# A change to a kernel

A Trainium2 kernel in raw Bass for eight cores. Each change is traced through the code before it is run; then its result is given, and at the end why.

## The inputs

From the reference program:

~~~python
kernel_name = 'mk_seq_preln_d1_jaxref_1024_a62dc0'
~~~

The reference program's inputs, by name, type and shape, before any split over the cores:

~~~text
L0_attn_x: float32 [8, 2048, 1024]
L0_attn_W_charge: float32 [1, 1024]
L0_attn_b_charge: float32 [1]
L0_attn_W_shell: float32 [64, 1024]
L0_attn_b_shell: float32 [64]
L0_attn_omega: float32 [32, 64]
L0_attn_rff_bias: float32 [32]
L0_attn_W_combine: float32 [64, 320]
L0_attn_W_v: float32 [1024, 1024]
L0_attn_b_v: float32 [1024]
L0_attn_W_out: float32 [1024, 1024]
L0_attn_b_out: float32 [1024]
L0_attn_log_temp: float32 []
L0_ffn_gate_w: float32 [16, 1024]
L0_ffn_expert_bias: float32 [16]
L0_ffn_w1: float32 [16, 512, 1024]
L0_ffn_b1: float32 [16, 512]
L0_ffn_w2: float32 [16, 1024, 512]
L0_ffn_b2: float32 [16, 1024]
L0_ffn_w3: float32 [16, 512, 1024]
L0_ffn_b3: float32 [16, 512]
L0_ffn_sw1: float32 [1024, 1024]
L0_ffn_sb1: float32 [1024]
L0_ffn_sw2: float32 [1024, 1024]
L0_ffn_sb2: float32 [1024]
L0_ffn_sw3: float32 [1024, 1024]
L0_ffn_sb3: float32 [1024]
~~~

## The kernel

This version passes the check below. Parts that the changes do not touch are left out, as marked.

~~~python
import math
import numpy as np
import ml_dtypes
import concourse.bass as bass
import concourse.mybir as mybir
from concourse.bass_utils import run_bass_kernel_spmd
F32 = mybir.dt.float32
BF16 = mybir.dt.bfloat16
AF = mybir.ActivationFunctionType
ALU = mybir.AluOpType
AX = mybir.AxisListType
I32 = mybir.dt.int32
N = 2048
D = 1024
NTT = 16
NDC = 8
DFF = 512
NE = 16
# ... lines 19 to 24 left out
PI_LO = float(np.nextafter(np.float32(np.pi), np.float32(0.0)))
DECAY = 0.03
BIGC = 12582912.0
CONSTVALS = [1e-5, 1.0, math.pi / 2, -0.5, -1.0, 0.5, 0.0, 0.1, BIGC, -BIGC, 0.0, 0.0]
# ... lines 29 to 31 left out
def column_of(table):
    at, out = 0, {}
    for nm, n in table:
        out[nm] = slice(at, at + n)
# ... lines 36 to 42 left out
    "w13": [NE * 128, 8192], "w2": [NE * 128, 4096],
    "sw13": [2, 128, 8192], "sw2": [128, 8192],
}
SB = 320
TB = 256
NOV = (2 * N - 1) // TB
NBLK = NE + NOV
NTILE = 3 * NE + 2 * NOV
NSLOT = NTILE * 128
OVER = NE * 384
PRECAST = (1, 3, 5, 7)
UNUSED = 4.0 * N
ROUTE_ROW = [
    ("rev", [16.0 - x for x in range(NE)]),
    ("base", [384.0 * x for x in range(NE)]),
    ("dcon", [float(OVER - SB) - 384.0 * x for x in range(NE)]),
# ... lines 59 to 64 stand in the diff
    def __init__(self, sem, known):
        self.sem = sem
        self.known = known
        self.at = {}
        self.n = 0
    def tick(self, *name):
        self.n += 1
        self.at[name] = self.n
        return self.sem, 1
    def of(self, *name):
        return self.sem, self.known.get(name, 1)
    def last(self):
        return self.sem, max(self.n, 1)
def program(known):
    nc = bass.Bass("TRN2", target_bir_lowering=False)
    x_in = nc.dram_tensor("x_in", [N, D], F32, kind="ExternalInput").ap()
    out = nc.dram_tensor("out", [N, D], F32, kind="ExternalOutput").ap()
    W = {k: nc.dram_tensor(k, shp, F32, kind="ExternalInput").ap() for k, shp in WEIGHT_SHAPES.items()}
    w13_bf = nc.dram_tensor("w13_bf", [max(1, len(PRECAST)), 128, 8192], BF16, kind="Internal").ap()
    w2_bf = nc.dram_tensor("w2_bf", [max(1, len(PRECAST)), 128, 4096], BF16, kind="Internal").ap()
    hs_dr = nc.dram_tensor("hs_dr", [2, 128, 8192], BF16, kind="Internal").ap()
# ... lines 86 to 92 stand in the diff
    cv = np.tile(np.array(CONSTVALS, np.float32)[None, :], (128, 1))
    cvals_d = nc.inline_tensor(cv, "c_cvals").ap()
# ... lines 95 to 105 stand in the diff
    A = nc.alloc_sbuf_tensor
    xres = A("xres", [128, NTT * D], F32)
    fmA = A("fmA", [128, NDC * N], BF16)
    fmB = A("fmB", [128, NTT * D], BF16)
    warena = A("warena", [128, 20480], BF16)
    hbuf = A("hbuf", [128, 8192], BF16)
    scr8 = A("scr8", [128, 2048], F32)
    pPT = A("pPT", [128, 2048], BF16)
    stage = [A("stage0", [128, 1024], BF16), A("stage1", [128, 1024], BF16)]
    s1a = A("s1a", [128, 512], F32)
    s1c = A("s1c", [128, 512], F32)
    idbf = A("idbf", [128, 128], BF16)
    idf = A("idf", [128, 128], F32)
    cmask = A("cmask", [128, 128], BF16)
    ones1 = A("ones1", [128, 128], BF16)
    cols = A("cols", [128, 16], F32)
# ... lines 122 to 136 left out
    gstat = scr8[:, 768:832]
    mask1, mask2, rtmp = s1c[:, 256:512], scr8[:, 0:256], scr8[:, 256:512]
    gval = scr8[:, 832:864]
    slots_f = scr8[:, 864:896]
    excol = scr8[:, 896:912]
    rcnt = scr8[:, 912:928]
    rsum = scr8[:, 928:944]
    rdel = scr8[:, 944:960]
    rpos, rtot, rinc, rslot = (scr8[:, 1024 + i * 256: 1280 + i * 256] for i in range(4))
    thr_cmp = s1a[:, 0:112]
    ex_cmp = s1a[:, 0:240]
    amask = scr8[:, 1792:1920].bitcast(BF16)
    keepf = hbuf[:, 6144:8192].bitcast(F32)
    keepi = hbuf[:, 6144:8192].bitcast(I32)
    NR = sum(len(v) for _, v in ROUTE_ROW)
    rc, at0 = {}, 0
    for nm, v in ROUTE_ROW:
# ... lines 154 to 171 stand in the diff
    xg = [(stage[0][:, :], stage[1][:, :], pPT[:, 0:1024]), (pPT[:, 1024:2048], hbuf[:, 3840:4864])]
    xT = [hbuf[:, 0:2560], fmB[:, 12288:14336]]
    hT = [hbuf[:, 2560:3840], fmB[:, 14336:15360]]
    bsil = [s1a[:, 0:SB], s1c[:, 0:SB], hbuf[:, 4864:5504].bitcast(F32), hbuf[:, 5504:6144].bitcast(F32)]
    W13 = [warena[:, 8192:16384], fmA[:, 0:8192]]
    W2 = [warena[:, 16384:20480], fmA[:, 8192:12288]]
    W13o, W2o = fmB[:, 0:8192], fmB[:, 8192:12288]
    SW2 = warena[:, 8192:16384]
    SHARED_AT = (8192, 0)
    ybuf = [warena[:, i * 2048:(i + 1) * 2048].bitcast(F32) for i in range(4)]
    yall = fmA[:, :].bitcast(F32)
    ssil = [hbuf[:, 4096:5120].bitcast(F32), hbuf[:, 5120:6144].bitcast(F32)]
    gatewT = scr8[:, 1024:2048].bitcast(BF16)
    brow0 = pPT[0:1, 0:1024]
    fmA_3d = fmA[:, :].rearrange("p (c t) -> p c t", t=N)
    P = nc.alloc_psum_tensor
# ... lines 188 to 195 left out
    psF = P("psF", [128, 512], F32)
# ... lines 197 to 201 left out
    def landed(name):
        if name not in sem:
            sem[name] = nc.alloc_semaphore("landed_" + name)
        return sem[name]
    def lnT(dc, c0, c1):
        return fmA[:, dc * N + c0: dc * N + c1]
# ... lines 208 to 222 left out
    def block_weights(b):
        x = b // 2
        return (W13[x % 2], W2[x % 2]) if b % 2 == 0 else (W13o, W2o)
    def weights_landed(kind, b):
        x = b // 2
        if b % 2:
            return landed(kind + "_over"), 16 * (x + 1)
        if x in PRECAST:
            return landed(f"{kind}_fetched"), 16 * (PRECAST.index(x) + 1)
        return landed(f"{kind}_cast{x % 2}"), 16 * (len([y for y in range(x % 2, x, 2) if y not in PRECAST]) + 1)
    def ybanks(ts):
        return (psC, psD) if ts % 2 == 0 else (psF, psH)
    wv_nat, wo_t = warena[:, 0:8192], warena[:, 8192:16384]
    wstage = fmB[:, 0:2 * NSMALL].bitcast(F32)
    wsq = fmB[:, 8192:9216]
    bout_row = fmB[0:1, 9216:10240]
    qexp_t, kexp_t = fmB[0:64, 4096:6144], fmB[0:64, 6144:8192]
    shn = [fmB[0:64, 10240 + c * 512: 10752 + c * 512] for c in range(4)]
# ... lines 241 to 245 left out
    kbuf = [pPT[:, 0:1024].bitcast(F32), pPT[:, 1024:2048].bitcast(F32)]
# ... lines 247 to 250 left out
    def wvo(dc):
        return fmB[:, 12288 + dc * 1024: 13312 + dc * 1024] if dc < 4 else warena[:, 12288 + dc * 1024: 13312 + dc * 1024]
    def vpp(kt):
        return fmB[:, kt * 1024:(kt + 1) * 1024] if kt < 12 else warena[:, kt * 1024 - 8192: kt * 1024 - 7168]
    def probsT(c, kt):
        at = (14336, 0, 8192, 0 if kt < 8 else 12288)[c] + kt * 512
        return warena[:, at:at + 512]
    ln2_ring = [stage[0][:, :], stage[1][:, :], pPT[:, 1024:2048]] + \
        [scr8[:, i * 512:(i + 1) * 512].bitcast(BF16) for i in range(4)]
    LN2_STORES = [32 * len(range(i, NTT, 7)) for i in range(7)]
    def ln_stage(ln, tt):
        return stage[tt % 2][:, :] if ln == 1 else ln2_ring[tt % 7]
# ... lines 263 to 265 left out
    for key in ([("w", i) for i in range(8)] + [("b", 0)] + [("v", i) for i in range(12)]
                + [k for i in range(4) for k in (("v", 12 + i), ("p", i))] + [("p", i) for i in range(4, NTT)]):
        pair_turn[key] = len(pair_turn)
    pair_key = list(pair_turn)
    def pair(*key):
        return (psC, psD) if pair_turn[key] % 2 == 0 else (psF, psH)
    def pair_freed(*key):
        kind, i = pair_key[pair_turn[key] - 2]
        return act.of("wvev1", i) if kind == "w" else dve.of("beff1") if kind == "b" else \
            act.of("vev1", i) if kind == "v" else dve.of("x1b", i)
    def rows_beside(tt):
        c, r = divmod(tt, 4)
        tiles = (r, 4 + r) if c == 0 else (8 + r,) if c == 1 else (12 + r,) if c == 2 else ()
        return [(qi, b) for qi in tiles for b in range(qi // 4 + 1)]
# ... lines 280 to 283 left out
    for tt in range(NTT):
# ... lines 285 to 294 left out
    for kt in range(NTT):
# ... lines 296 to 299 left out
    def score_freed(*key):
# ... lines 301 to 303 left out
        kind, a, b = score_key[n]
        return dve.of("rmx", a, b) if kind == "r" else act.of("exp", a, b) if kind == "t" else act.of("mxe", a)
# ... lines 306 to 313 left out
    def gpsimd_program(e):
        e.wait_ge(*dve.of("ones"))
        e.affine_select(idbf[:, :], ones1[:, :], [[1, 128]], ALU.is_equal, 0.0,
# ... lines 317 to 326 left out
        def expert_hidden(x):
            return W["w13"][x * 128:(x + 1) * 128, :]
        def expert_output(x):
            return W["w2"][x * 128:(x + 1) * 128, :]
        def cast_hidden(x):
            e.dma_start(out=pieces(W13[x % 2]), in_=pieces(expert_hidden(x))).then_inc(landed(f"w13_cast{x % 2}"), 16)
        def cast_output(x):
            e.dma_start(out=pieces(W2[x % 2]), in_=pieces(expert_output(x))).then_inc(landed(f"w2_cast{x % 2}"), 16)
        def cast_shared(half):
            at = SHARED_AT[half]
            e.dma_start(out=pieces(warena[:, at:at + 8192]), in_=pieces(W["sw13"][half])
                        ).then_inc(landed(f"sw13_{half}"), 16)
        for i, x in enumerate(PRECAST):
            e.dma_start(out=pieces(w13_bf[i]), in_=pieces(expert_hidden(x))).then_inc(landed(f"cw13_{x}"), 16)
            e.dma_start(out=pieces(w2_bf[i]), in_=pieces(expert_output(x))).then_inc(landed(f"cw2_{x}"), 16)
        e.wait_ge(*pe.of("pv", 11))
# ... lines 343 to 354 stand in the diff
            for i, n in enumerate(block_rows(b)):
                c = block_tile(b, i)
                e.indirect_dma_start(out=xg[b % 2][i][0:n, :], out_offset=None, in_=ln2_dr,
                                     in_offset=bass.IndirectOffsetOnAxis(ap=gidx[0:n, c:c + 1], axis=0),
                                     bounds_check=lim_x, oob_is_err=False).then_inc(landed(f"xg{b % 2}"), 16)
        def gather_hidden(j):
            e.indirect_dma_start(out=W13o, out_offset=None, in_=W["w13"],
                                 in_offset=bass.IndirectOffsetOnAxis(ap=widx[:, j:j + 1], axis=0),
                                 bounds_check=lim_x, oob_is_err=False).then_inc(landed("w13_over"), 16)
        def gather_output(j):
            e.indirect_dma_start(out=W2o, out_offset=None, in_=W["w2"],
                                 in_offset=bass.IndirectOffsetOnAxis(ap=widx[:, j:j + 1], axis=0),
                                 bounds_check=lim_x, oob_is_err=False).then_inc(landed("w2_over"), 16)
        def scatter_y(b, i):
            n, c, r = block_rows(b)[i], block_tile(b, i), out_turn[b, i] % 4
            e.wait_ge(*dve.of("yev", b, i))
            e.indirect_dma_start(out=y_dr,
                                 out_offset=bass.IndirectOffsetOnAxis(ap=sidx[0:n, c:c + 1], axis=0),
                                 in_=ybuf[r][0:n, :], in_offset=None,
# ... lines 374 to 401 stand in the diff
        for b in range(NBLK + 1):
            x = b // 2
            if b >= 1:
                scatter_y(b - 1, 0)
            if b % 2 == 0 and b + 3 < NBLK:
                e.wait_ge(*pe.of("btr", b + 1))
                gather_x(b + 3)
            if b >= 1:
                scatter_y(b - 1, 1)
            if b % 2 and b + 3 < NBLK:
                e.wait_ge(*pe.of("btr2", b + 1))
                gather_x(b + 3)
            if b % 2 and x + 1 < NOV:
                e.wait_ge(*pe.of("bh", b))
                gather_hidden(x + 1)
            if b % 2 == 0 and x + 2 < NE and x + 2 not in PRECAST:
                e.wait_ge(*pe.of("bh", b))
                cast_hidden(x + 2)
            if b == NBLK - 3:
                e.wait_ge(*pe.of("bh", b))
                e.dma_start(out=pieces(SW2), in_=pieces(W["sw2"])).then_inc(landed("sw2"), 16)
            if b % 2 and b >= 1:
                scatter_y(b - 1, 2)
            x = (b - 1) // 2
            if b >= 1 and (b - 1) % 2 and x + 1 < NOV:
                e.wait_ge(*pe.of("by", b - 1, 1))
                gather_output(x + 1)
            if b % 2 and x + 2 < NE and x + 2 not in PRECAST:
                e.wait_ge(*pe.of("by", b - 1, 2))
                cast_output(x + 2)
            if b == NBLK - 2:
# ... lines 433 to 438 stand in the diff
        e.dma_start(out=biasf[:, :], in_=W["biases"]).then_inc(landed("biases"), 16)
        e.dma_start(out=wstage, in_=W["small"]).then_inc(landed("small"), 16)
        for g in range(1, 8, 2):
            e.dma_start(out=xres[:, g * 2048:(g + 1) * 2048].rearrange("p (t d) -> p t d", d=D),
                        in_=x_in[g * 256:(g + 1) * 256, :].rearrange("(t p) d -> p t d", p=128)
# ... lines 444 to 453 stand in the diff
            e.dma_start(out=ln2_dr[tt * 128: tt * 128 + 64, :], in_=ln_stage(2, tt)[0:64, :]
                        ).then_inc(landed(f"ln2s{tt % 7}"), 16)
        def fetch_hidden(i, x):
            e.wait_ge(landed(f"cw13_{x}"), 16)
            if x >= 2:
                e.wait_ge(*pe.of("bh", 2 * (x - 2)))
            e.dma_start(out=W13[x % 2], in_=w13_bf[i]).then_inc(landed("w13_fetched"), 16)
        def fetch_output(i, x):
            e.wait_ge(landed(f"cw2_{x}"), 16)
            if x >= 2:
                e.wait_ge(*pe.of("by", 2 * (x - 2), 2))
            e.dma_start(out=W2[x % 2], in_=w2_bf[i]).then_inc(landed("w2_fetched"), 16)
# ... lines 466 to 479 stand in the diff
        e.wait_ge(*pe.of("by", NBLK - 2, 1))
        for half in range(2):
            e.dma_start(out=fmB[:, half * 8192:(half + 1) * 8192], in_=hs_dr[half]).then_inc(landed(f"hsr{half}"), 16)
        for r in range(4):
            e.wait_ge(landed(f"ysc{r}"), 16 * len(range(r, len(out_turn), 4)))
        for ts in range(NTT):
            r = ts % 4
            if ts >= 4:
                e.wait_ge(*dve.of("yadd2", ts - 4))
            e.dma_start(out=yall[:, r * 2048: r * 2048 + 1024], in_=y_dr[ts * 128:(ts + 1) * 128, :]
                        ).then_inc(landed(f"yt{r}"), 16)
            e.dma_start(out=yall[:, r * 2048 + 1024: r * 2048 + 2048], in_=y_dr[N + ts * 128: N + (ts + 1) * 128, :]
                        ).then_inc(landed(f"yt{r}"), 16)
        for r in range(4):
            e.wait_ge(landed(f"out{r}"), 16 * NTT // 4)
    def tensor_program(e):
# ... lines 496 to 500 left out
        def group2(pc, pd, lhs, rc, rd_, pre_c=(), pre_d=(), first=True, final=True):
# ... lines 502 to 506 left out
            for i, l in enumerate(lhs):
                opens = first and i == 0 and not pre_c
                closes = final and i == n - 1
                e.matmul(pc, l, rc[i], start=opens, stop=closes)
# ... lines 511 to 524 left out
        for s in range(20):
            if s < NTT:
# ... lines 527 to 538 left out
            if s % 4 == 3 and 7 <= s:
# ... lines 540 to 543 left out
                group(psF[0:64, :], [(ones_f[0:64, :], kbuf[c % 2][0:64, :])]).then_inc(*pe.tick("n2", c))
# ... lines 545 to 682 left out
        for qi in range(4, NTT):
# ... lines 684 to 686 left out
        for half in range(2):
            HB = SHARED_AT[half]
            e.wait_ge(landed(f"sw13_{half}"), 16)
            for tc in range(4):
                if half == 0 and tc == 3:
                    e.wait_ge(*act.of("lnev", 2, NTT - 1))
                for fc in range(4):
# ... lines 694 to 696 left out
                        e.wait_ge(*act.of("ssi", j - 2))
                    elif j == 1:
                        e.wait_ge(*dve.of("x1b", NTT - 1))
                    else:
                        e.wait_ge(*act.of("exp", 3, NTT - 1))
                        e.wait_ge(*dve.of("gev", NTT - 5))
                    group(p1[:, :], [(warena[:, HB + dc * 512 + fc * 128: HB + dc * 512 + (fc + 1) * 128],
                                      lnT(dc, tc * 512, (tc + 1) * 512)) for dc in range(NDC)]
                          ).then_inc(*pe.tick("sh1", half, tc, fc))
                    if j >= 2:
                        e.wait_ge(*dve.of("shm", j - 2))
                    group(p3[:, :], [(warena[:, HB + 4096 + dc * 512 + fc * 128: HB + 4096 + dc * 512 + (fc + 1) * 128],
                                      lnT(dc, tc * 512, (tc + 1) * 512)) for dc in range(NDC)]
                          ).then_inc(*pe.tick("sh3", half, tc, fc))
                    if j < 2:
                        turn_ln2(NTT - 2 + j)
# ... lines 713 to 729 stand in the diff
                        for fc_ in range(4):
                            e.matmul(psC[:, fc_ * NOV:(fc_ + 1) * NOV], b1nat[:, fc_ * 128:(fc_ + 1) * 128], onehot,
                                     start=True, stop=True)
                        for fc_ in range(4):
                            m = e.matmul(psC[:, 64 + fc_ * NOV: 64 + (fc_ + 1) * NOV],
                                         b3nat[:, fc_ * 128:(fc_ + 1) * 128], onehot, start=True, stop=True)
                        m.then_inc(*pe.tick("bsel"))
        def block_transpose(b, i):
            n = block_rows(b)[i]
            if i == 0:
                e.wait_ge(landed(f"xg{b % 2}"), 16 * len(block_rows(b)) * (b // 2 + 1))
            if i > 0:
                e.wait_ge(*act.of("xtev", b, i - 1))
            elif b > 0:
                e.wait_ge(*act.of("xtev", b - 1, len(block_rows(b - 1)) - 1))
            transposes([psE[:, dc * n:(dc + 1) * n] for dc in range(8)],
                       [xg[b % 2][i][0:n, dc * 128:(dc + 1) * 128] for dc in range(8)],
# ... lines 747 to 776 left out
        e.wait_ge(*dve.of("shm", 31))
# ... lines 778 to 790 left out
        for b4 in range(4):
# ... lines 792 to 795 left out
            transposes([psF[0:16, i * 128:(i + 1) * 128] for i in range(4)],
                       [gatew[:, (b4 * 4 + i) * 16:(b4 * 4 + i + 1) * 16] for i in range(4)],
                       idf).then_inc(*pe.tick("gtr", b4))
# ... lines 799 to 804 left out
        for ts in range(NTT):
# ... lines 806 to 809 left out
            group2(pc[:, :], pd[:, :],
                   [fmB[:, fcg * 2048 + ts * 128: fcg * 2048 + (ts + 1) * 128] for fcg in range(8)],
# ... lines 812 to 816 left out
    def scalar_program(e):
# ... lines 818 to 826 left out
        e.wait_ge(*act.last())
        e.activation(cols[:, 7:8], cols[:, 6:7], AF.Exp, scale=-1.0).then_inc(*act.tick("sp_exp"))
        e.wait_ge(*act.last())
        e.activation(cols[:, 6:7], cols[:, 7:8], AF.Ln, bias=1.0).then_inc(*act.tick("sp_ln"))
        def ln_rstd(ln, tt):
# ... lines 832 to 835 left out
            e.wait_ge(*act.last())
# ... lines 837 to 847 left out
        for s in range(22):
            if s < NTT:
                ln_rstd(1, s)
            if 2 <= s < NTT + 2:
                ln_evict(1, s - 2)
            if s % 4 == 3 and 7 <= s:
# ... lines 854 to 857 left out
                e.wait_ge(*act.last())
# ... lines 859 to 862 left out
            if s % 4 == 1 and 9 <= s:
# ... lines 864 to 867 left out
                e.wait_ge(*act.last())
# ... lines 869 to 874 left out
        def turns(c):
            e.wait_ge(*dve.of("prb", c))
            e.activation(kbuf[c % 2], (psA, psB)[c % 2][:, :], AF.Copy, bias=BIGC, scale=1.0 / TWO_PI
                         ).then_inc(*act.tick("k", c))
            e.wait_ge(*act.last())
            e.activation(kbuf[c % 2], kbuf[c % 2], AF.Copy, bias=-BIGC).then_inc(*act.tick("kr", c))
        def sines(c):
# ... lines 882 to 887 left out
            e.wait_ge(*act.last())
# ... lines 889 to 931 left out
        for qi in range(NTT):
# ... lines 933 to 943 left out
        ln_rstd(2, NTT - 1)
        for j in range(32):
            half, tc, fc = j // 16, j // 4 % 4, j % 4
            e.wait_ge(*pe.of("sh1", half, tc, fc))
            if j >= 2:
                e.wait_ge(*dve.of("shm", j - 2))
            if j == 3:
                e.wait_ge(*dve.of("gev", NTT - 1))
                e.activation(s1c[:, 0:256], s1a[:, 0:256], AF.Sigmoid).then_inc(*act.tick("gsig"))
            e.activation(ssil[j % 2], hbanks(j % 2)[0][:, :], AF.Silu,
                         bias=bsb1[:, half * 4 + fc: half * 4 + fc + 1]).then_inc(*act.tick("ssi", j))
            if j < 2:
                ln_evict(2, NTT - 2 + j)
        def xt_evict(b, i):
            n, nb = block_rows(b)[i], block_tokens(b)
            e.wait_ge(*pe.of(("btr0", "btr", "btr2")[i], b))
# ... lines 960 to 966 stand in the diff
            xt_evict(0, i)
        e.wait_ge(*dve.of("bo3"))
        for b in range(NBLK):
            nb, x = block_tokens(b), b // 2
            for fc in range(4):
                n = 4 * b + fc
                bias = bb1[:, fc * 16 + x: fc * 16 + x + 1] if b % 2 == 0 else bo1[:, fc * NOV + x: fc * NOV + x + 1]
                e.wait_ge(*pe.of("bg", b, fc, 0))
                if n >= 4:
                    e.wait_ge(*dve.of("hm", n - 4))
                e.activation(bsil[n % 4][:, 0:nb], hidden_bank(b, fc, 0)[:, 0:nb], AF.Silu, bias=bias
                             ).then_inc(*act.tick("bsi", n))
                if fc % 2 and b + 1 < NBLK:
                    xt_evict(b + 1, fc // 2)
            if b % 2 and b + 1 < NBLK:
                xt_evict(b + 1, 2)
        for g in range(NTT):
# ... lines 984 to 986 left out
    def vector_program(e):
        def after_own():
            e.wait_ge(*dve.last())
# ... lines 990 to 1002 left out
        e.tensor_tensor(cols[:, 5:6], cols[:, 5:6], cols[:, 6:7], ALU.add).then_inc(*dve.tick("sp_add"))
# ... lines 1004 to 1008 left out
        e.tensor_copy(idf[:, :], idbf[:, :]).then_inc(*dve.tick("idf"))
        def ln_stats(ln, tt):
            par = tt % 2
            bn = bno[:, par * 12:(par + 1) * 12]
# ... lines 1013 to 1016 left out
            e.bn_aggr(aggo[:, par * 2:(par + 1) * 2], bn).then_inc(*dve.tick("bag", ln, tt))
        def ln_scale(ln, tt):
            par = tt % 2
# ... lines 1020 to 1025 left out
            elif ln == 2:
                e.wait_ge(*pe.of("lntr", 1, NTT - 1))
            e.tensor_scalar(ln_stage(ln, tt), xres[:, tt * D:(tt + 1) * D], aggo[:, par * 2: par * 2 + 1],
                            lncol[:, par * 2 + 1: par * 2 + 2], ALU.subtract, ALU.mult).then_inc(*dve.tick("lnm", ln, tt))
        for s in range(23):
            if s < NTT:
# ... lines 1032 to 1034 left out
            if 1 <= s < NTT + 1:
                ln_scale(1, s - 1)
            if s % 4 == 0 and 8 <= s:
                c = (s - 8) // 4
                e.wait_ge(*pe.of("n2", c))
                e.tensor_scalar_max(tbuf[c % 2][0:64, :], psF[0:64, :], 1e-24).then_inc(*dve.tick("n2m", c))
            if s % 4 == 2 and 10 <= s:
                c = (s - 10) // 4
                e.wait_ge(*act.of("rn", c))
                e.tensor_tensor(shn[c], scr8[0:64, c * 512:(c + 1) * 512], tbuf[c % 2][0:64, :], ALU.mult
                                ).then_inc(*dve.tick("shn", c))
        def phases(c):
            ps = (psA, psB)[c % 2][:, :]
            e.wait_ge(*pe.of("proj", c))
            e.tensor_scalar(ps, ps, rff, 64.0 * TWO_PI, ALU.add, ALU.add).then_inc(*dve.tick("prb", c))
        def reduced(c):
            ps = (psA, psB)[c % 2][:, :]
            e.wait_ge(*act.of("kr", c))
            e.scalar_tensor_tensor(tbuf[c % 2], kbuf[c % 2], -C1, ps, ALU.mult, ALU.add).then_inc(*dve.tick("t1", c))
            after_own()
            e.scalar_tensor_tensor(tbuf[c % 2], kbuf[c % 2], -C2, tbuf[c % 2], ALU.mult, ALU.add
# ... lines 1056 to 1058 left out
        def products(c):
# ... lines 1060 to 1062 left out
            e.scalar_tensor_tensor(tp(1, c)[0:64, :], q2, MAGS[2] * RFF_SCALE, ph, ALU.mult, ALU.mult
                                   ).then_inc(*dve.tick("tp2", c))
            e.tensor_tensor(q2, q2, q, ALU.mult).then_inc(*dve.tick("q3", c))
            e.scalar_tensor_tensor(tp(2, c)[0:64, :], q4, MAGS[4] * RFF_SCALE, ph, ALU.mult, ALU.mult
                                   ).then_inc(*dve.tick("tp4", c))
            after_own()
            e.scalar_tensor_tensor(tp(1, c)[64:128, :], q2, MAGS[3] * RFF_SCALE, ph, ALU.mult, ALU.mult
                                   ).then_inc(*dve.tick("tp3", c))
            e.scalar_tensor_tensor(ph, q, MAGS[1] * RFF_SCALE, ph, ALU.mult, ALU.mult).then_inc(*dve.tick("tp1", c))
        def features(c):
# ... lines 1073 to 1077 left out
            e.tensor_tensor(phiQ[0:64, c * 512:(c + 1) * 512], ps, qexp_t[:, c * 512:(c + 1) * 512], ALU.mult
                            ).then_inc(*dve.tick("phiq", c))
            e.tensor_tensor(phiK[0:64, c * 512:(c + 1) * 512], ps, kexp_t[:, c * 512:(c + 1) * 512], ALU.mult
# ... lines 1081 to 1101 left out
        def maxima(c):
# ... lines 1103 to 1112 left out
            e.scalar_tensor_tensor(rest, top, -1.0, part[:, :, 0], ALU.mult, ALU.subtract).then_inc(*dve.tick("mxq", c))
# ... lines 1114 to 1123 left out
        def attended(qi):
# ... lines 1125 to 1132 left out
            e.scalar_tensor_tensor(xs0, pc[:, :], rd, xs0, ALU.mult, ALU.add).then_inc(*dve.tick("x1a", qi))
            e.scalar_tensor_tensor(xs1, pd[:, :], rd, xs1, ALU.mult, ALU.add).then_inc(*dve.tick("x1b", qi))
# ... lines 1135 to 1151 left out
        for qi in range(NTT):
            attended(qi)
        ln_scale(2, NTT - 1)
        gate(NTT - 4, psG)
# ... lines 1156 to 1159 left out
        def per_token(ap):
            return ap.unsqueeze(2).broadcast_to([128, 16, 16])
        def per_expert(ap):
            return ap.unsqueeze(1).broadcast_to([128, 16, 16])
        logits, biased, sig = s1a[:, 0:256], s1a[:, 256:512], s1c[:, 0:256]
        best, cand = gstat[:, 0:16], gstat[:, 16:32]
        w_1, w_2, den = gstat[:, 32:48], gstat[:, 48:64], gstat[:, 0:16]
        def pick(mask):
# ... lines 1168 to 1170 left out
            e.tensor_tensor(v3(rtmp), v3(biased), per_token(best), ALU.is_equal).then_inc(*dve.tick("ties"))
            after_own()
            e.tensor_tensor(v3(rtmp), v3(rtmp), per_expert(rc["rev"]), ALU.mult).then_inc(*dve.tick("ranked"))
            after_own()
            e.reduce_max(cand, v3(rtmp), AX.X).then_inc(*dve.tick("first"))
            after_own()
            e.tensor_tensor(v3(mask), v3(rtmp), per_token(cand), ALU.is_equal).then_inc(*dve.tick("mask"))
        def routing():
            after_own()
            for i in range(3, 7):
                e.wait_ge(landed(f"ln2s{i}"), LN2_STORES[i])
            e.wait_ge(landed("route"), 16)
            e.tensor_tensor(v3(biased), v3(logits), per_expert(ebias_bc[:, 0:16]), ALU.add).then_inc(*dve.tick("gbias"))
            pick(mask1)
            yield
            after_own()
            e.scalar_tensor_tensor(biased, mask1, -1e30, biased, ALU.mult, ALU.add).then_inc(*dve.tick("gb2"))
            pick(mask2)
            after_own()
            e.tensor_tensor(turned(amask), v3(mask1), v3(mask2), ALU.add).then_inc(*dve.tick("amask"))
            yield
            e.wait_ge(*act.of("gsig"))
            e.tensor_tensor(rtmp, mask1, sig, ALU.mult).then_inc(*dve.tick("gs1"))
            after_own()
            e.reduce_sum(w_1, v3(rtmp), AX.X).then_inc(*dve.tick("gw1"))
            e.tensor_tensor(biased, mask2, sig, ALU.mult).then_inc(*dve.tick("gs2"))
# ... lines 1197 to 1199 left out
            e.tensor_tensor(den, w_1, w_2, ALU.add).then_inc(*dve.tick("gden"))
# ... lines 1201 to 1205 left out
            e.tensor_tensor(gval[:, 0:16], w_1, den, ALU.mult).then_inc(*dve.tick("g1"))
            e.tensor_tensor(gval[:, 16:32], w_2, den, ALU.mult).then_inc(*dve.tick("g2"))
            after_own()
            e.tensor_tensor(v3(rtmp), v3(mask1), per_token(gval[:, 0:16]), ALU.mult).then_inc(*dve.tick("gm1"))
            e.tensor_tensor(v3(biased), v3(mask2), per_token(gval[:, 16:32]), ALU.mult).then_inc(*dve.tick("gm2"))
            after_own()
            e.tensor_tensor(gatew, rtmp, biased, ALU.add).then_inc(*dve.tick("gw"))
            yield
            e.wait_ge(*pe.of("rank"))
            e.tensor_copy(rtot, psF[:, 256:512]).then_inc(*dve.tick("rtot"))
            after_own()
            e.tensor_tensor_scan(rinc, rc["keep"], rtot, 0.0, ALU.mult, ALU.add).then_inc(*dve.tick("rinc"))
# ... lines 1218 to 1220 left out
            e.tensor_tensor(rpos, psF[:, 0:256], rtot, ALU.add).then_inc(*dve.tick("rpos"))
            yield
            count = rinc.rearrange("p (b a) -> p b a", a=16)[:, :, 15:16]
            e.tensor_tensor(thr_cmp.rearrange("p (a b) -> p a b", b=7), count.broadcast_to([128, 16, 7]),
                            rc["thr"].unsqueeze(1).broadcast_to([128, 16, 7]), ALU.is_gt).then_inc(*dve.tick("over"))
# ... lines 1226 to 1228 left out
            e.tensor_tensor_scan(rsum, rc["one"], rcnt, 0.0, ALU.mult, ALU.add).then_inc(*dve.tick("rsum"))
            after_own()
            e.tensor_tensor(rcnt, rsum, rcnt, ALU.subtract).then_inc(*dve.tick("rbeg"))
            after_own()
            e.scalar_tensor_tensor(rdel, rcnt, float(TB), rc["dcon"], ALU.mult, ALU.add).then_inc(*dve.tick("rdel"))
            after_own()
            e.scalar_tensor_tensor(v3(rtmp), v3(rpos), float(SB), per_token(rdel), ALU.is_ge, ALU.mult
                                   ).then_inc(*dve.tick("shift"))
            e.tensor_tensor(v3(rslot), v3(rpos), per_token(rc["base"]), ALU.add).then_inc(*dve.tick("base"))
            after_own()
            e.tensor_tensor(rslot, rslot, rtmp, ALU.add).then_inc(*dve.tick("slot"))
            yield
            after_own()
            e.tensor_tensor(v3(rtmp), turned(rslot), v3(mask1), ALU.mult).then_inc(*dve.tick("sl1"))
            e.tensor_tensor(v3(biased), turned(rslot), v3(mask2), ALU.mult).then_inc(*dve.tick("sl2"))
            after_own()
# ... lines 1245 to 1252 stand in the diff
            after_own()
            e.reduce_sum(excol[:, 0:NOV], cmp3, AX.X).then_inc(*dve.tick("ex"))
            after_own()
            e.tensor_scalar(onehot, excol[0:16, 0:NOV], rc["p"][0:16, :], None, ALU.is_equal
                            ).then_inc(*dve.tick("onehot"))
            e.tensor_scalar(widx, excol[:, 0:NOV], 128.0, rc["p"], ALU.mult, ALU.add).then_inc(*dve.tick("widx"))
        after_own()
        route = routing()
        for j in range(32):
            half, tc, fc = j // 16, j // 4 % 4, j % 4
            fcg = half * 4 + fc
            e.wait_ge(*pe.of("sh3", half, tc, fc))
            e.wait_ge(*act.of("ssi", j))
            e.scalar_tensor_tensor(fmB[:, fcg * 2048 + tc * 512: fcg * 2048 + (tc + 1) * 512],
                                   hbanks(j % 2)[1][:, :], bsb3[:, fcg: fcg + 1], ssil[j % 2], ALU.add, ALU.mult
# ... lines 1268 to 1282 stand in the diff
        after_own()
        def evict_y(b, i):
            n, u = block_rows(b)[i], out_turn[b, i]
            pc, pd = ybanks(u)
            e.wait_ge(*pe.of("by", b, i))
            if u >= 4:
                e.wait_ge(landed(f"ysc{u % 4}"), 16 * (u // 4))
            e.tensor_copy(ybuf[u % 4][0:n, 0:512], pc[0:n, :]).then_inc(*dve.tick("yev0", b, i))
            e.tensor_copy(ybuf[u % 4][0:n, 512:1024], pd[0:n, :]).then_inc(*dve.tick("yev", b, i))
        for b in range(NBLK + 1):
            nb, x = block_tokens(b), b // 2
            for fc in range(4):
                n = 4 * b + fc
                if b < NBLK:
                    bias = bb3[:, fc * 16 + x: fc * 16 + x + 1] if b % 2 == 0 else bo3[:, fc * NOV + x: fc * NOV + x + 1]
                    e.wait_ge(*act.of("bsi", n))
# ... lines 1299 to 1301 left out
                    e.scalar_tensor_tensor(hT[b % 2][:, fc * nb:(fc + 1) * nb], hidden_bank(b, fc, 1)[:, 0:nb], bias,
                                           bsil[n % 4][:, 0:nb], ALU.add, ALU.mult).then_inc(*dve.tick("hm", n))
# ... lines 1304 to 1307 left out
        for b4 in range(4):
            e.wait_ge(*pe.of("gtr", b4))
            e.tensor_copy(gatewT[0:16, b4 * 512:(b4 + 1) * 512], psF[0:16, 0:512]).then_inc(*dve.tick("gtev", b4))
        for ts in range(NTT):
# ... lines 1312 to 1315 left out
            e.tensor_tensor(xs[:, 0:512], pc[:, :], xs[:, 0:512], ALU.add).then_inc(*dve.tick("sye0", ts))
            e.tensor_tensor(xs[:, 512:1024], pd[:, :], xs[:, 512:1024], ALU.add).then_inc(*dve.tick("sye1", ts))
            e.wait_ge(landed(f"yt{r}"), 32 * (ts // 4 + 1))
            after_own()
            e.scalar_tensor_tensor(xs, yall[:, r * 2048: r * 2048 + 1024], gval[:, ts: ts + 1], xs, ALU.mult, ALU.add
                                   ).then_inc(*dve.tick("yadd1", ts))
            after_own()
            e.scalar_tensor_tensor(xs, yall[:, r * 2048 + 1024: r * 2048 + 2048], gval[:, 16 + ts: 17 + ts], xs,
                                   ALU.mult, ALU.add).then_inc(*dve.tick("yadd2", ts))
# ... lines 1325 to 1337 left out
def laid_out(inputs):
    g = {k: np.asarray(v, dtype=np.float32) for k, v in inputs.items() if k != "L0_attn_x"}
    def on_partitions(w):
        return w.T.reshape(-1, 128, w.shape[0]).transpose(1, 0, 2).reshape(128, -1)
    w1, w3, w2 = (np.stack([on_partitions(w) for w in g["L0_ffn_" + k]]) for k in ("w1", "w3", "w2"))
    s1, s3 = g["L0_ffn_sw1"], g["L0_ffn_sw3"]
    g["wv"], g["woT"] = on_partitions(g["L0_attn_W_v"].T), on_partitions(g["L0_attn_W_out"])
    g["w13"], g["w2"] = np.concatenate([w1, w3], axis=2), w2
    g["sw13"] = np.stack([np.concatenate([on_partitions(s1[h:h + 512]), on_partitions(s3[h:h + 512])], axis=1)
                          for h in (0, 512)])
    g["sw2"] = on_partitions(g["L0_ffn_sw2"])
    small, biases = np.zeros((128, NSMALL), np.float32), np.zeros((128, NBIAS), np.float32)
    shell_charge = np.concatenate([g["L0_attn_W_shell"], np.repeat(g["L0_attn_W_charge"], 64, axis=0)])
    small[:, SMALL_AT["sq"]] = on_partitions(shell_charge)
    small[:, SMALL_AT["gate"]] = on_partitions(g["L0_ffn_gate_w"])
    small[0:64, SMALL_AT["om"]] = np.tile(g["L0_attn_omega"].T, (1, 4))
    combine = np.concatenate([g["L0_attn_W_combine"].T, np.zeros((64, 64), np.float32)])
    small[:, SMALL_AT["wc"]] = combine.reshape(3, 128, 64).transpose(1, 0, 2).reshape(128, 192)
    small[:, SMALL_AT["bv"]] = g["L0_attn_b_v"].reshape(8, 128).T
    biases[:, BIAS_AT["sq"]] = np.concatenate([g["L0_attn_b_shell"], np.repeat(g["L0_attn_b_charge"], 64)])[:, None]
    biases[:, BIAS_AT["rff"]] = np.tile(g["L0_attn_rff_bias"], 4)[:, None]
# ... lines 1359 to 1365 left out
    return {k: np.ascontiguousarray(g[k].reshape(shp)) for k, shp in WEIGHT_SHAPES.items()}
def kernel(**inputs):
    x = np.ascontiguousarray(np.asarray(inputs["L0_attn_x"], dtype=np.float32))
# ... lines 1369 to 1374 left out
    return np.stack([np.asarray(r["out"]) for r in res.results], axis=0)
~~~

## The check

Each version is built for the chip and then run in the instruction-level simulator with its race detector on. The run must end, and the outputs must be finite and agree with the reference within bounds. A version can fail by a data race, a semaphore race, a deadlock, NaN or inf, wrong values, a read of memory that it has not written, or a refusal by the build. The simulator fills memory that was never written with NaN and refuses most reads of bytes that still belong to an earlier tile.

## Change 1, to the kernel above

~~~diff
--- before.py
+++ after.py
@@ -59,6 +59,7 @@
     ("thr", [float(SB + TB * j) for j in range(7)]),
     ("jj", [float(j) for j in range(NOV)]),
     ("one", [1.0] * NE),
+    ("count", [float(i) for i in range(129)]),
     ("keep", [0.0 if t == 0 else 1.0 for x in range(NE) for t in range(NTT)]),
 ]
 class Done:
@@ -86,7 +87,6 @@
     sw13_bf = nc.dram_tensor("sw13_bf", [2, 128, 8192], BF16, kind="Internal").ap()
     ln2_dr = nc.dram_tensor("ln2_dr", [N, D], BF16, kind="Internal").ap()
     y_dr = nc.dram_tensor("y_dr", [2 * N, D], F32, kind="Internal").ap()
-    slot_dr = nc.dram_tensor("slot_dr", [NSLOT, 1], F32, kind="Internal").ap()
     cmv = np.zeros((128, 128), np.float32)
     cmv[np.triu_indices(128, 1)] = -1e30
     cmask_d = nc.inline_tensor(cmv.astype(ml_dtypes.bfloat16), "c_mask").ap()
@@ -95,11 +95,9 @@
     pos = np.arange(N, dtype=np.float64)
     qexp_d = nc.inline_tensor(np.exp(-DECAY * pos)[None, :].astype(ml_dtypes.bfloat16).copy(), "c_qexp").ap()
     kexp_d = nc.inline_tensor(np.exp(DECAY * pos)[None, :].astype(ml_dtypes.bfloat16).copy(), "c_kexp").ap()
-    slot0_d = nc.inline_tensor(np.full((NSLOT, 1), UNUSED, np.float32), "c_slot0").ap()
     row = np.concatenate([np.array(v, np.float32) for _, v in ROUTE_ROW])
     p_ = np.arange(128, dtype=np.float32)[:, None]
-    tok = np.arange(NTT, dtype=np.float32)[None, :] * 128 + p_
-    route_np = np.concatenate([np.tile(row[None, :], (128, 1)), p_, tok, tok + N], axis=1)
+    route_np = np.concatenate([np.tile(row[None, :], (128, 1)), p_], axis=1)
     route_d = nc.inline_tensor(np.ascontiguousarray(route_np, np.float32), "c_route").ap()
     above_d = nc.inline_tensor(np.triu(np.ones((128, 128), np.float32), 1).astype(ml_dtypes.bfloat16),
                                "c_above").ap()
@@ -154,18 +152,19 @@
         rc[nm] = keepf[:, at0:at0 + len(v)]
         at0 += len(v)
     rc["p"] = keepf[:, NR:NR + 1]
-    rc["tok"] = keepf[:, NR + 1:NR + 33]
-    above = keepf[:, NR + 33:NR + 97].bitcast(BF16)
-    k0 = NR + 97
-    slots_i = keepi[:, k0:k0 + 32]
+    above = keepf[:, NR + 1:NR + 65].bitcast(BF16)
+    k0 = NR + 65
+    slot_hi, slot_lo = gstat[:, 0:32], gstat[:, 32:64]
     gidx = keepi[:, k0 + 32:k0 + 32 + NTILE]
     sidx = keepi[:, k0 + 110:k0 + 110 + NTILE]
+    flag_f = rtmp[:, 0:NTILE]
     widx = keepi[:, k0 + 188:k0 + 188 + NOV]
     bo1 = keepf[:, k0 + 204:k0 + 264]
     bo3 = keepf[:, k0 + 264:k0 + 324]
     onehot = keepf[0:16, k0 + 324:k0 + 324 + NOV]
-    gidx_f = keepf[:, k0 + 340:k0 + 340 + NTILE]
-    slot_rows = stage[0][0:NTILE, 0:256].bitcast(F32)
+    token_f = keepf[:, k0 + 340:k0 + 340 + NTILE]
+    at_place = [warena[:, 16384 + i * 1024: 17408 + i * 1024] for i in range(2)]
+    at_tile = [warena[:, 18432:19680], pPT[:, 0:1248]]
     b1nat = s1a[0:16, 0:512]
     b3nat = s1c[0:16, 0:512]
     b2bf = pPT[0:16, 1024:2048]
@@ -343,12 +342,6 @@
         cast_shared(0)
         e.wait_ge(*pe.of("pv", NTT - 1))
         cast_shared(1)
-        cast_output(0)
-        e.wait_ge(landed("slot0"), 16)
-        e.wait_ge(*dve.of("sloti"))
-        for c in range(2 * NTT):
-            e.indirect_dma_start(out=slot_dr, out_offset=bass.IndirectOffsetOnAxis(ap=slots_i[:, c:c + 1], axis=0),
-                                 in_=rc["tok"][:, c:c + 1], in_offset=None).then_inc(landed("slots"), 16)
         lim_x, lim_y = e.to_reg(N - 1), e.to_reg(2 * N - 1)
         assert NE * 128 == N
         def gather_x(b):
@@ -374,28 +367,20 @@
                                  bounds_check=lim_y, oob_is_err=False).then_inc(landed(f"ysc{r}"), 16)
         e.wait_ge(*pe.of("sh3", 0, 3, 3))
         cast_hidden(0)
-        e.wait_ge(*pe.of("slT"))
+        e.wait_ge(*pe.of("places", 3))
+        cast_output(0)
         for i in range(7):
             e.wait_ge(landed(f"ln2s{i}"), LN2_STORES[i])
-        for i in range(3):
-            e.memset(xg[0][i], 0.0).then_inc(*pool.tick("xz0", i))
-        e.memset(xg[1][0], 0.0).then_inc(*pool.tick("xz1", 0))
         e.wait_ge(*dve.of("gidx"))
-        e.wait_ge(*pool.last())
         gather_x(0)
         e.wait_ge(*dve.of("shm", 31))
-        e.memset(xg[1][1], 0.0).then_inc(*pool.tick("xz1", 1))
-        e.wait_ge(*pool.last())
         gather_x(1)
         if 1 not in PRECAST:
             cast_hidden(1)
             cast_output(1)
         e.wait_ge(landed("hs0"), 16)
-        e.memset(W13o, 0.0).then_inc(*pool.tick("w13z"))
-        e.wait_ge(landed("hs1"), 16)
-        e.memset(W2o, 0.0).then_inc(*pool.tick("w2z"))
-        e.wait_ge(*pool.last())
         gather_hidden(0)
+        e.wait_ge(landed("hs1"), 16 * 4)
         gather_output(0)
         e.wait_ge(*pe.of("btr2", 0))
         gather_x(2)
@@ -433,6 +418,8 @@
                 e.wait_ge(*pe.of("btr2", NBLK - 1))
                 e.dma_start(out=b2bf, in_=W["L0_ffn_b2"]).then_inc(landed("b2"), 16)
                 e.dma_start(out=brow0, in_=W["L0_ffn_sb2"][None, :]).then_inc(landed("sb2"), 16)
+    def hidden_part(ap, tc):
+        return ap.rearrange("p (f t) -> p f t", t=2048)[:, :, tc * 512:(tc + 1) * 512]
     def sync_program(e):
         e.dma_start(out=cvals[:, :], in_=cvals_d).then_inc(landed("cvals"), 16)
         e.dma_start(out=cmask[:, :], in_=cmask_d).then_inc(landed("cmask"), 16)
@@ -444,10 +431,8 @@
                         ).then_inc(landed(f"x{g}"), 16)
         e.dma_start(out=qexp_t, in_=qexp_d[0:1, :].partition_broadcast(64)).then_inc(landed("qexp"), 16)
         e.dma_start(out=kexp_t, in_=kexp_d[0:1, :].partition_broadcast(64)).then_inc(landed("kexp"), 16)
-        e.dma_start(out=slot_dr.rearrange("(a b) o -> a (b o)", b=128),
-                    in_=slot0_d.rearrange("(a b) o -> a (b o)", b=128)).then_inc(landed("slot0"), 16)
         e.wait_ge(*dve.of("phik", 3))
-        e.dma_start(out=keepf[:, 0:NR + 33], in_=route_d).then_inc(landed("route"), 16)
+        e.dma_start(out=keepf[:, 0:NR + 1], in_=route_d).then_inc(landed("route"), 16)
         e.dma_start(out=above, in_=above_d).then_inc(landed("above"), 16)
         for tt in range(NTT):
             e.wait_ge(*dve.of("lnm", 2, tt))
@@ -466,14 +451,12 @@
         e.wait_ge(*dve.of("widx"))
         e.dma_start(out=b1nat, in_=W["L0_ffn_b1"]).then_inc(landed("b1nat"), 16)
         e.dma_start(out=b3nat, in_=W["L0_ffn_b3"]).then_inc(landed("b3nat"), 16)
-        e.wait_ge(landed("slots"), 16 * 2 * NTT)
-        e.wait_ge(landed("ln2s0"), LN2_STORES[0])
-        e.dma_start(out=slot_rows, in_=slot_dr.rearrange("(a b) o -> a (b o)", b=128)
-                    ).then_inc(landed("slot_rows"), 16)
         e.wait_ge(*dve.of("shm", 15))
         e.dma_start(out=hs_dr[0], in_=fmB[:, 0:8192]).then_inc(landed("hs0"), 16)
-        e.wait_ge(*dve.of("shm", 31))
-        e.dma_start(out=hs_dr[1], in_=fmB[:, 8192:16384]).then_inc(landed("hs1"), 16)
+        for tc in range(4):
+            e.wait_ge(*dve.of("shm", 19 + 4 * tc))
+            e.dma_start(out=hidden_part(hs_dr[1], tc), in_=hidden_part(fmB[:, 8192:16384], tc)
+                        ).then_inc(landed("hs1"), 16)
         for i, x in enumerate(PRECAST):
             fetch_hidden(i, x)
             fetch_output(i, x)
@@ -713,17 +696,21 @@
                     if j < 3:
                         e.wait_ge(*dve.of("gev", NTT - 4 + j))
                         gate(NTT - 3 + j, psG)
-                    if j == 7:
+                    if j == 5:
                         e.wait_ge(*dve.of("amask"))
                         e.wait_ge(landed("above"), 16)
                         e.matmul(psF[:, 0:256], above, amask, start=True, stop=True)
                         e.matmul(psF[:, 256:512], ones1[:, :], amask, start=True, stop=True
                                  ).then_inc(*pe.tick("rank"))
-                    if j == 28:
-                        e.wait_ge(*dve.of("rpos"))
-                        e.wait_ge(landed("slot_rows"), 16)
-                        e.transpose(psF[:, 0:NTILE], slot_rows, idf[0:NTILE, 0:NTILE]
-                                    ).then_inc(*pe.tick("slT"))
+                    if 11 <= j < 19 and j % 2:
+                        batch = (j - 11) // 2
+                        e.wait_ge(*dve.of("tiles", batch))
+                        for i in range(8):
+                            m = e.matmul(psF[:, 0:2 * NTILE], at_place[batch % 2][:, i * 128:(i + 1) * 128],
+                                         at_tile[batch % 2][:, i * 2 * NTILE:(i + 1) * 2 * NTILE],
+                                         start=batch == 0 and i == 0, stop=batch == 3 and i == 7)
+                        m.then_inc(*pe.tick("places", batch))
+                    if j == 20:
                         e.wait_ge(*dve.of("onehot"))
                         e.wait_ge(landed("b1nat"), 16)
                         e.wait_ge(landed("b3nat"), 16)
@@ -960,7 +947,7 @@
             if b >= 2 and i == 0:
                 e.wait_ge(*pe.of("bh", b - 2))
             if b == 1 and i == 0:
-                e.wait_ge(landed("hs1"), 16)
+                e.wait_ge(landed("hs1"), 16 * 4)
             e.copy(xT[b % 2].rearrange("p (c t) -> p c t", t=nb)[:, :, i * 128: i * 128 + n],
                    psE[:, 0:8 * n].rearrange("p (c t) -> p c t", t=n)).then_inc(*act.tick("xtev", b, i))
         for i in range(3):
@@ -1245,8 +1232,33 @@
             e.reduce_sum(slots_f[:, 0:16], v3(rtmp), AX.X).then_inc(*dve.tick("slf1"))
             e.reduce_sum(slots_f[:, 16:32], v3(biased), AX.X).then_inc(*dve.tick("slf2"))
             after_own()
-            e.tensor_copy(slots_i, slots_f).then_inc(*dve.tick("sloti"))
-            yield
+            e.tensor_scalar(slot_hi, slots_f, 1.0 / 128, -127.0 / 256, ALU.mult, ALU.add).then_inc(*dve.tick("slq"))
+            after_own()
+            e.tensor_scalar_add(slot_hi, slot_hi, BIGC).then_inc(*dve.tick("slr"))
+            after_own()
+            e.tensor_scalar_add(slot_hi, slot_hi, -BIGC).then_inc(*dve.tick("slh"))
+            after_own()
+            e.scalar_tensor_tensor(slot_lo, slot_hi, -128.0, slots_f, ALU.mult, ALU.add).then_inc(*dve.tick("sll"))
+            after_own()
+            for batch in range(4):
+                cs = slice(batch * 8, (batch + 1) * 8)
+                both = at_tile[batch % 2].rearrange("p (c w t) -> p c w t", w=2, t=NTILE)
+                col, par = both[:, :, 0, :], both[:, :, 1, :]
+                if batch >= 2:
+                    e.wait_ge(*pe.of("places", batch - 2))
+                e.tensor_tensor(at_place[batch % 2].rearrange("p (c t) -> p c t", t=128),
+                                rc["count"][:, 0:128].unsqueeze(1).broadcast_to([128, 8, 128]),
+                                slot_lo[:, cs].unsqueeze(2).broadcast_to([128, 8, 128]), ALU.is_equal
+                                ).then_inc(*dve.tick("place", batch))
+                e.tensor_tensor(par, rc["count"][:, 0:NTILE].unsqueeze(1).broadcast_to([128, 8, NTILE]),
+                                slot_hi[:, cs].unsqueeze(2).broadcast_to([128, 8, NTILE]), ALU.is_equal
+                                ).then_inc(*dve.tick("tile", batch))
+                after_own()
+                e.tensor_tensor(col, par, rc["count"][:, 1 + batch * 8: 9 + batch * 8].unsqueeze(2)
+                                .broadcast_to([128, 8, NTILE]), ALU.mult).then_inc(*dve.tick("tilec", batch))
+                after_own()
+                e.tensor_scalar_mul(par, par, rc["p"]).then_inc(*dve.tick("tiles", batch))
+                yield
             cmp3 = ex_cmp.rearrange("p (a b) -> p a b", b=16)
             e.tensor_tensor(cmp3, rsum.unsqueeze(1).broadcast_to([128, NOV, 16]),
                             rc["jj"].unsqueeze(2).broadcast_to([128, NOV, 16]), ALU.is_le).then_inc(*dve.tick("exc"))
@@ -1268,15 +1280,25 @@
                                    ).then_inc(*dve.tick("shm", j))
             if j < 3:
                 gate(NTT - 3 + j, psG)
-            if 2 <= j < 5 or j >= 7:
+            if j >= 2:
                 next(route, None)
-            if j == 28:
-                e.wait_ge(*pe.of("slT"))
-                e.tensor_copy(sidx, psF[:, 0:NTILE]).then_inc(*dve.tick("sidx"))
-                e.tensor_scalar(gidx_f, psF[:, 0:NTILE], float(N), -float(N), ALU.is_ge, ALU.mult
-                                ).then_inc(*dve.tick("gidx_f"))
+            if j == 19:
+                e.wait_ge(*pe.of("places", 3))
+                e.tensor_copy(flag_f, psF[:, NTILE:2 * NTILE]).then_inc(*dve.tick("slp"))
                 after_own()
-                e.tensor_tensor(gidx, gidx_f, psF[:, 0:NTILE], ALU.add).then_inc(*dve.tick("gidx"))
+                e.scalar_tensor_tensor(token_f, psF[:, 0:NTILE], 128.0, flag_f, ALU.mult, ALU.add
+                                       ).then_inc(*dve.tick("slt"))
+                after_own()
+                e.tensor_scalar(flag_f, token_f, 64.0, UNUSED + 128.0, ALU.is_lt, ALU.mult).then_inc(*dve.tick("slu"))
+                after_own()
+                e.scalar_tensor_tensor(token_f, token_f, -128.0, flag_f, ALU.add, ALU.add).then_inc(*dve.tick("slv"))
+                after_own()
+                e.tensor_copy(sidx, token_f).then_inc(*dve.tick("sidx"))
+                after_own()
+                e.tensor_scalar(flag_f, token_f, float(N), -float(N), ALU.is_ge, ALU.mult).then_inc(*dve.tick("slc"))
+                after_own()
+                e.tensor_tensor(gidx, flag_f, token_f, ALU.add).then_inc(*dve.tick("gidx"))
+            if j == 21:
                 e.wait_ge(*pe.of("bsel"))
                 e.tensor_copy(bo1, psC[:, 0:4 * NOV]).then_inc(*dve.tick("bo1"))
                 e.tensor_copy(bo3, psC[:, 64:64 + 4 * NOV]).then_inc(*dve.tick("bo3"))
~~~

### Trace

1. Hunks in diff order.
 - ROUTE_ROW gains "count" (129 values), so NR grows by 129.
 - `slot_dr` and `slot0_d` go, and the token columns leave the route constant.
 - The keepf map shifts. New views are `slot_hi`/`slot_lo` (gstat), `flag_f` (rtmp), `token_f`, `at_place` (warena 16384:18432) and `at_tile` (warena 18432:19680 and pPT 0:1248).
 - GpSimd: the slot scatter goes, `cast_output(0)` moves behind `places 3`, the memsets of xg, W13o and W2o go, and `hs1` is waited at 64.
 - Sync: the slot0 store and slot_rows load go, and the hs1 store is split in four.
 - PE: the rank matmuls move from j==7 to j==5, `places` batches run at odd j from 11 to 17, and bsel moves to j==20.
 - ACT: `hs1` is waited at 64.
 - DVE: the routing generator gets one-hot batches, is advanced at every j >= 2, and index building moves to j==19 and bo1/bo3 to j==21.

2. Constants. NOV = 4095//256 = 15, so NTILE = 48+30 = 78. `at_tile` needs 8*2*78 = 1248 bf16: 18432+1248 = 19680 and pPT 0:1248 both match. `at_place` needs 8*128 = 1024 each, which also matches. PE output is psF[:, 0:156] fp32, 624 bytes, inside one bank. keepf has 1024 words. NR = 16*3+7+15+16+129+256 = 471 if the six left-out lines hold only rows like those printed; k0 = 536 and `token_f` would end at 954, within 1024. "count" row slices reach 1+24+8 = 33 and 128, inside 129.

3. Arithmetic. `slot_hi` rounds slot/128 - 127/256 to the nearest integer through BIGC. For slot 0 this is round(-0.496) = 0; for slot 127 it is round(0.496) = 0; for slot 128 it is round(0.504) = 1. So it gives floor. `slot_lo` = slot - 128*hi. Column weights 1+c and p are at most 32 and 127, exact in bf16. Empty places total 0, which is below 64 and becomes 8192+128-128 = UNUSED. An occupied place gives (1+c)*128+p-128 = c*128+p. The values are right.

4. PE accumulation. `start=batch == 0 and i == 0` opens the group and `stop=batch == 3 and i == 7` closes it. Between j=11 and j=17 the printed PE code puts nothing else in psF, and rpos reads psF before batch 0 in the DVE's order. The first matmul clears the bank's bits, as the Trainium skill's PSUM page describes for `first_mm`. This holds.

5. Does each in-order queue reach its waits? The generator's segments are counted by the printed yields: after `pick(mask1)` (1), after "amask" (2), after "gw" (3), after "rpos" (4), after "slot" (5). The next segment runs "sl1" through batch 0 and yields (6), because the yield after "sloti" was removed. Then come batch 1 (7), batch 2 (8), batch 3 (9) and the "exc"/"widx" tail (10). Few lines are hidden inside the segments. The old schedule (three advances at j=2..4, the next at j=7 with rank at PE j==7) agrees with "rank" opening segment 4, and the new one puts it at j=5 with rank at PE j==5. The hidden spans of three lines after "rinc" and "over" fit one operation between two waits on own work: the subtraction before rpos and the sum into rcnt.

6. The condition is now `if j >= 2: next(route, None)`, once per j after `shm j`. So segments run at j=2, 3, 4, 5, 6; batch 0 runs at j=7, batch 1 at j=8, batch 2 at j=9 and batch 3 at j=10.

7. First trips. Segment 4 at DVE j=5 waits for "rank". PE at j=5 needs `shm 3` for its second group and amask from DVE j=3. Both exist, so this passes. Batches 0 and 1 have no `places` wait.

8. Middle trip. DVE j=9 has issued `shm 9`, then runs `if batch >= 2: e.wait_ge(*pe.of("places", batch - 2))`, here `places 0`. PE issues it at j=11 after `sh3`. PE j=11 waits `ssi 9` (left-out lines appear to hold the branch) and, in print, `if j >= 2: e.wait_ge(*dve.of("shm", j - 2))`, that is `shm 9`. Both are met. `tiles 0` is from j=7. So `places 0` arrives.

9. Last trip. DVE j=10 issues `shm 10` and enters batch 3, which waits for `places 1`. PE gives batch (j-11)//2 = 1 at j=13. PE j=12 needs `shm 10`, which is there. PE j=13 must first issue its p3 group, behind `shm 11`. But `shm 11` comes from DVE iteration j=11, after the DVE leaves `next(route)` of j=10.

10. Is there another way out? The `places` matmuls stand after the p3 group in PE program order, and the wait sits in front of that group. The semaphore value of `places 1` counts every earlier PE tick, including `sh3` of j=13, so earlier ticks cannot reach it. ACT's `ssi 13` also needs `shm 11`, and no other engine issues a `shm`. The DVE queue is strict FIFO per the Trainium skill's page on PSUM, so iteration 11 cannot overtake the blocked wait. DVE waits for PE j=13, and PE j=13 waits for DVE j=11: a cycle. One additional yield before batch 3 would break it, but none is printed and the hidden gaps fit without one.

11. Other places, briefly. pPT 1024:1248 of `at_tile[1]` overlaps ring entry 2 of the ln2 staging, whose last store is tile 9. Routing waits only `ln2s3` to `ln2s6`. The removed GpSimd memsets stood behind all seven. The Trainium skill's DMA page says completion is not FIFO per issuing engine. No printed wait on that store's own semaphore orders its read before batch 1's write at DVE j=8. Left-out lines could supply one. This is a possible race.

12. Without the xg memsets, skipped rows of xg[1][1] = hbuf 3840:4864 can show the fp32 words of `ssil[0]` (hbuf 4096:5120) as bf16, where low halves can be NaN patterns. The scatter skips those rows by `bounds_check=lim_y`, but NaN could arise on the way. W13o and W2o hold finite shared-expert values after `hs0` and `hs1`, and stage and pPT hold finite bf16. `W2[0]` (warena 16384:20480) is cast only after `places 3`, so it does not overwrite the one-hots.

13. Weighing. The cycle between `places 1` and `shm 11` holds on every schedule the printed lines allow. The NaN lies after it, at block 1. The staging overlap is earlier, at DVE j=8, but hangs on unseen ordering and on how DMA queues are judged. The forecast is a hang in the shared-expert loop, with DVE at j=10 and PE at j=13.

Verdict before the run: it deadlocks (chance of passing: 6 in 100).

### Result

The version deadlocked.

~~~text
DeadlockException: Deadlock detected!
simulate(): machine quiescent with 5 timeline(s) still parked — deadlock:
  Core 0: DVE waits for PE, PE waits for DVE.
  Core 0: DVE is stuck at I-8507 (EventSemaphore, just before kernel.py:1249): pe_done (Sem100) is 218 and must be >= 220. PE I-2105 (Matmult, kernel.py:482) would add 1, but comes 8 instructions after I-2097, where PE is stuck; 464 more instructions would add to it.
  Core 0: PE is stuck at I-2097 (EventSemaphore, just before kernel.py:482): dve_done (Sem102) is 386 and must be >= 391. DVE I-8508 (TensorTensor, kernel.py:1249) would add 1, but comes 1 instruction after I-8507, where DVE is stuck; 385 more instructions would add to it.
  Core 0: ACT is stuck at I-7118 (EventSemaphore, just before kernel.py:940): dve_done (Sem102) is 386 and must be >= 391. DVE I-8508 (TensorTensor, kernel.py:1249) would add 1, but comes 1 instruction after I-8507, where DVE is stuck; 385 more instructions would add to it.
  Core 0: PL is stuck at I-9477 (EventSemaphore, just before kernel.py:331): pe_done (Sem100) is 218 and must be >= 224. PE I-2105 (Matmult, kernel.py:482) would add 1, but comes 8 instructions after I-2097, where PE is stuck; 464 more instructions would add to it.
  Core 0: SP is stuck at I-9909 (EventSemaphore, just before kernel.py:452): dve_done (Sem102) is 386 and must be >= 395. DVE I-8508 (TensorTensor, kernel.py:1249) would add 1, but comes 1 instruction after I-8507, where DVE is stuck; 385 more instructions would add to it.
~~~

## Trying a fix

Step 9 found it. DVE is stuck before `place 3` at `dve_done` 386, needing `places 1` as `pe_done` 220. PE's 218 is `sh1` of j=13; it awaits `shm 11`: 386, four batch-3 ticks, then 391. The unconditional `if j >= 2` must skip j=10; step 11's store needs its wait.

~~~diff
--- before.py
+++ after.py
@@ -1165,5 +1165,5 @@
         def routing():
             after_own()
-            for i in range(3, 7):
+            for i in range(2, 7):
                 e.wait_ge(landed(f"ln2s{i}"), LN2_STORES[i])
             e.wait_ge(landed("route"), 16)
@@ -1281,5 +1281,5 @@
             if j < 3:
                 gate(NTT - 3 + j, psG)
-            if j >= 2:
+            if j >= 2 and j != 10:
                 next(route, None)
             if j == 19:
~~~

Batch 3 now runs at DVE j=11, behind `shm 11`, so PE j=13 can issue `places 1`. PE first needs `tiles 3` at j=17. `widx` moves to j=12, well before `bsel` at j=20. The added `ln2s2` wait covers the last reader of pPT 1024:1248. The remaining risk is what the deadlock hid: stale rows in xg[1][1] without the memset, and buffer lifetimes in left-out lines. A pass is likelier than not. Chance of passing: 80 in 100.

The patched version produced NaN or inf.

~~~text
NonfiniteError: psE has 15806 nan elements, 12.05902099609375%
~~~

### A second try, on top of the first

The deadlock is gone; a second fault that it hid shows. psE, filled by `block_transpose`, holds 15806 NaN. `gidx` marks unused places with 8192 - 2048 = 6144, above `lim_x` = 2047, so `gather_x` skips those rows and old bytes stay. The ln2 rows and one-hots in the stages and pPT are finite. But xg[1][1], hbuf 3840:4864, reaches below `ssil[0]` into hbuf 3840:4096, which was never written on partitions 67 to 127 and holds the NaN fill there; it also overlaps `ssil[0]` at 4096:5120, whose fp32 words, read as bf16, have low halves that can be NaN or inf, as step 12 found. That this tile gave all 15806 is likely; the message names no block. The change set it off by removing `e.memset(xg[1][1], 0.0)` and its wait. Both must return between `shm 31` and `gather_x(1)`, since `ssil[0]` is in use until `shm 30`. The other removed memsets covered finite data and stay out.

~~~diff
--- before.py
+++ after.py
@@ -375,4 +375,6 @@
         gather_x(0)
         e.wait_ge(*dve.of("shm", 31))
+        e.memset(xg[1][1], 0.0).then_inc(*pool.tick("xz1", 1))
+        e.wait_ge(*pool.last())
         gather_x(1)
         if 1 not in PRECAST:
~~~

The memset follows the last read of `ssil[0]`, and the wait on `pool.last()` orders it before the gather, as in the passing kernel. Skipped rows of xg[1][1] then read as zero, and later gathers leave only zeros or finite ln2 rows there. What remains open is another non-finite source in left-out uses of the stages or pPT, or a fault in the overflow blocks, whose skipped weights now keep finite shared hidden values. Chance of passing: 84 in 100.

The patched version passed the check.

The pass confirms the moved batch with the restored memset, and that xg[1][1] supplied the NaN values; the patched version was not run on a chip. One removed memset and its wait are given back. The `ln2s2` wait was in both tries, and "step 11's store needs its wait" turns a possible race into a fact. "must skip j=10" is too strong: a later batch 3 is one repair; issuing `places 1` earlier on PE is another.

## Why change 1 failed

Two rules decide the case. A two-buffer ring filled by one in-order queue and emptied by another ends only if the batch that frees a buffer is issued without anything that stands behind the wait for it. Before the change the slots had no such ring: they went through DRAM by Pool scatters.

The order comes from the code and the message. VectorE is a strict FIFO and matmuls stay in program order, so a chip would hang too (not run).

The second rule: a gather that skips out-of-bounds rows leaves the old bytes, so where those rows are read afterwards, as `block_transpose` reads them here, they must already be finite in the destination's dtype. A finite fp32 word gives no such promise for its low half read as bf16. The memset behind `shm 31` protected this before the change.

The trace in hindsight. Steps 9 and 10 decided the deadlock, and step 12 named part of the exposure that surfaced once it was gone; the patched version clears it with `e.memset(xg[1][1], 0.0)` before `gather_x(1)`.

Step 2 is false in "if the six left-out lines hold only rows": lines 59 to 64 are printed in the diff, so NR = 471 is settled. Step 5 rested on a guess about hidden lines between yields; the counts 386 to 395 settle the schedule after batch 2.

Step 11's overlap of `at_tile[1]` with ring entry 2 is now behind a wait for `ln2s2`. No run reported a race there, and the run that stopped at the deadlock, without that wait, had already passed batch 1's write. Whether a chip needs the wait stays open.

To carry over. When work is interleaved into two engines' loops over a ring of buffers, tabulate for each batch the iteration that issues it and the one that waits to reuse its buffer, then check that the issuing iteration needs nothing the waiting engine produces later. Before a clearing write is removed, check what every skipped row that is later read would hold in the new dtype.
